# Two attention layers, then a routed mixture-of-experts feed-forward phase

A Trainium2 kernel in raw Bass, and a series of changes to it. Each change is traced through the code, then its result is given.

The attention part walks every compute engine through the same list of steps, with eight runs made of two layers of four batches. For each slot `score` writes query-key products into a ring of PSUM banks, the scalar engine writes their exponentials into `prob`, the vector engine or GpSimd masks those that need it, and `weigh` accumulates the value products of a query tile in `ps_v[q % 2]`. A finished tile is copied to `sums` at step `last_of[q] + PV_LAG`, then turned, divided, turned again, projected and added to `x` at the steps listed in `stages_of_end`. The next units' projections are prepared beside this, in `ps_v` banks that `spare_bank` lends between tiles, or for the last unit in bank 5 of `ps_s`. Counting semaphores such as `exped`, `weighed` and `post`, together with the `reader` entry of each bank, order the engines; an expert phase follows.

## The inputs

The reference program's inputs, by name, type and shape:

~~~text
L0_attn_hidden: float32 [4, 1024, 128]
L0_attn_norm1_w: float32 [128]
L0_attn_norm2_w: float32 [128]
L0_attn_g_wq: float32 [128, 128]
L0_attn_g_kv_down: float32 [128, 32]
L0_attn_g_k_up: float32 [32, 32]
L0_attn_g_v_up: float32 [32, 32]
L0_attn_g_wo: float32 [128, 128]
L0_attn_l_wq: float32 [128, 128]
L0_attn_l_wk: float32 [128, 32]
L0_attn_l_wv: float32 [128, 32]
L0_attn_l_wo: float32 [128, 128]
L0_ffn_sg_w: float32 [256, 128]
L0_ffn_su_w: float32 [256, 128]
L0_ffn_sd_w: float32 [128, 256]
L0_ffn_router_w: float32 [8, 128]
L0_ffn_routing_bias: float32 [8]
L0_ffn_wg: float32 [8, 256, 128]
L0_ffn_wu: float32 [8, 256, 128]
L0_ffn_wd: float32 [8, 128, 256]
~~~

## The kernel

This version passes the check below. Parts that the changes do not touch are left out, as marked.

~~~python
from contextlib import ExitStack
import concourse.bass as bass
from concourse import mybir
F32 = mybir.dt.float32
U32 = mybir.dt.uint32
BF16 = mybir.dt.bfloat16
ALU = mybir.AluOpType
ACT = mybir.ActivationFunctionType
AX = mybir.AxisListType
P = 128
D = 128
HEADS, GROUPS, HD = 16, 4, 8
REP = HEADS // GROUPS
B, S = 4, 1024
TPB = S // P
TILES = B * TPB
WINDOW = 32
CT = 4
CN = CT * P
CHUNKS = TILES // CT
QK = (HEADS + GROUPS) * HD
KV = GROUPS * HD
PROJ = QK + KV
PARTS = 3
ROWS = PARTS * PARTS * HD
KPAD = 96
VW = 32
EXPERTS, FF = 8, 256
UNITS = (1 + EXPERTS) * FF // P
WEIGHTS = 2 * FF + FF // P * D
EXPERT_LOADS = 6
RMS_EPS, LN_EPS = 1e-6, 1e-5
BANK = 512
AHEAD = 2
def count(unit, per, nth):
    return (unit + AHEAD) * per + nth
def pair_count(c, par):
    return (c - par) * 8 + (AHEAD + 1) * 16
def prime(engine, semaphore, per):
    engine.nop().then_inc(semaphore, AHEAD * per)
def nth(steps, name):
    return steps.index(name) + 1
BATCH_CHUNKS = TPB // CT
PREPARE = [(0, "square"), (1, "sum"), (2, "invert"), (3, "refine"), (4, "scale", 0), (6, "scale", 1),
# ... lines 45 to 54 left out
PREPARE_STEPS = 31
RING_SLOTS, RING_BANKS = 3, 2
TILE_SLOTS = (0, 3)
PROB_SLOTS = 6
TILE_PROBS = (0, 3, 5, 8)
PROB_BANKS = PROB_SLOTS * RING_BANKS
PV_LAG = 3
LAYERS = 2
RUNS = LAYERS * B
def slots_of_run(run):
    slots = []
    if run >= B:
        for qt in range(TPB):
            slots.append([("full", run, qt, qt, g, g * BANK) for g in range(3)])
            last = [("full", run, qt, qt, 3, 0)]
            if qt:
                last.append(("corner", run, qt, qt - 1, None, BANK))
            slots.append(last)
        return slots
    for qt in range(TPB):
        for kt in [qt] + list(range(qt)):
            for first in range(0, GROUPS, RING_BANKS):
                slots.append([("full", run, qt, kt, first + k, k * BANK) for k in range(RING_BANKS)])
    return slots
STACK_DMAS = 2 * PARTS * PARTS
def attention_layers(nc, st):
    x, ident, ident_bf, eps, q_dram, k_dram = (
        st[k] for k in ("x", "ident", "ident_bf", "rms_eps", "q_dram", "k_dram"))
    slots, first_slot = [], []
    for run in range(RUNS):
        first_slot.append(len(slots))
        slots += slots_of_run(run)
    first_slot.append(len(slots))
    N = len(slots)
    QTILES = RUNS * TPB
    q_of = lambda it: it[1] * TPB + it[2]
    last_of = {}
    for n, items in enumerate(slots):
        for it in items:
            last_of[q_of(it)] = n
    L1 = first_slot[B]
    assert L1 % RING_SLOTS == 0 and L1 % PROB_SLOTS == 0
    score_bank = [n % RING_SLOTS * RING_BANKS if n < L1 else TILE_SLOTS[(n - L1) % 2] for n in range(N)]
    prob_bank = [n % PROB_SLOTS * RING_BANKS if n < L1 else TILE_PROBS[(n - L1) % 4] for n in range(N)]
    score_ring = [RING_SLOTS if n < L1 else len(TILE_SLOTS) for n in range(N)]
    prob_ring = [PROB_SLOTS if n < L1 else len(TILE_PROBS) for n in range(N)]
    order = [q_of(it) for items in slots for it in items]
    weighed_upto = [sum(len(items) for items in slots[:n + 1]) for n in range(N)]
    tile_weighed = [len(order) - order[::-1].index(q) for q in range(QTILES)]
    run_weighed = [weighed_upto[first_slot[run + 1] - 1] for run in range(RUNS)]
    pool_masks, dve_masks, pool_upto, dve_upto = {}, {}, [], []
    for n, items in enumerate(slots):
        diagonal = [it for it in items if it[0] == "full" and it[2] == it[3]]
        if n >= L1 and (n - L1) % 2:
            pool_masks[n] = items
        elif diagonal:
            dve_masks[n] = diagonal
        pool_upto.append(sum(len(m) for m in pool_masks.values()))
        dve_upto.append(len(dve_masks))
    first_weighed = [min(n for n in range(N) if q_of(slots[n][0]) == q) + 1 + PV_LAG for q in range(QTILES)]
    stages_of_end, added_step = [], []
    for q in range(QTILES):
        pause = 2 if q < B * TPB and 3 <= q % TPB < TPB - 1 else 1
        begin = max(last_of[q] + PV_LAG + pause, added_step[-1] if q else 0)
        stages_of_end.append([begin, begin + pause, begin + 2 * pause])
        added_step.append(begin + 2 * pause)
    assert all(added_step[q] < first_weighed[q + 2] for q in range(QTILES - 2))
    def spare_bank(unit, step):
        if unit == RUNS - 1:
            return 2
        done = sum(added < step for added in added_step)
        limit = first_weighed[done + 1] if done + 1 < QTILES else step + 2
        return (done + 1) % 2 if step + 1 < limit else None
    bank_for = {}
    def plan(unit, begin):
        stages, shift = [], 0
        for when, name, *place in sorted(PREPARE, key=lambda stage: stage[0]):
            if name in ("turn_tokens", "project", "turn_parts"):
                while spare_bank(unit, begin + when + shift) is None:
                    shift += 1
                bank_for[unit, name, *place] = spare_bank(unit, begin + when + shift)
            stages.append((begin + when + shift, name, *place))
        return stages
    plans = [plan(0, -PREPARE_STEPS - 1)]
    for unit in range(1, RUNS):
        plans.append(plan(unit, max(plans[-1][-1][0] + 1, added_step[(unit - B + 1) * TPB - 1] + 1 if unit >= B else 0)))
    beside = {}
    for unit, stages in enumerate(plans):
        for when, *stage in stages:
            beside.setdefault(when, []).append((unit, *stage))
    planned = [stages[-1][0] + 1 for stages in plans]
    STEPS_ALL = range(plans[0][0][0], max(added_step[-1], max(beside)) + 1)
    POST = ["denominators", "heads", "heads_moved", "added"]
    ROPE = ["cosine", "sine_even", "sine_odd", "values"]
    NORM = ["head_sum", "head_mean", "head_square", "head_product", "head_factor", "head_scale", "normed"]
    SUM, SPLITS = 6, 3
    def layer(run):
        return run // B
    with ExitStack() as ctx:
        def sb(name, shape, dt=F32):
            return ctx.enter_context(nc.sbuf_tensor(name, shape, dt))
        def ps(name, shape, dt=F32):
            return ctx.enter_context(nc.psum_tensor(name, shape, dt))
        def sem(name):
            return ctx.enter_context(nc.semaphore(name))
        def two(name, shape, dt=F32):
            return [sb(f"{name}{p}", shape, dt) for p in range(2)]
        qs, ks, va, vc = (st[k] for k in ("qs", "ks", "va", "vc"))
        v_all = sb("v_all", [P, TILES, KV])
        prob = sb("prob", [P, PROB_BANKS * BANK])
        sums = sb("sums", [P, REP, P])
        rden = sb("rden", [P, REP, GROUPS])
        on = sb("on", [P, GROUPS, REP, HD])
        ot = sb("ot", [P, P])
        band, edge, window = sb("band", [P, P]), sb("edge", [P, WINDOW]), sb("window", [P, P])
        ps_s = ps("ps_s", [P, RING_SLOTS * RING_BANKS * BANK])
        ps_v = [ps(f"ps_v{p}", [P, REP, P]) for p in range(2)]
        def scores_at(n, at_col, width):
            first = score_bank[n] * BANK + at_col
            return ps_s[:, first:first + width]
        def probs_at(n, at_col, width):
            first = prob_bank[n] * BANK + at_col
            return prob[:, first:first + width]
        def side(bank):
            return ps_s[:, 5 * BANK:6 * BANK] if bank == 2 else ps_v[bank][:].rearrange("p r n -> p (r n)")
        def side_tokens(unit, c):
            return side(bank_for[unit, "turn_tokens", c])
        def side_projected(unit, c, h):
            return side(bank_for[unit, "project", c, h]).rearrange("p (t d) -> p t d", t=2)
        def side_parts(unit, c, h):
            return side(bank_for[unit, "turn_parts", c, h]).bitcast(BF16).rearrange("p (t i n) -> p t i n", t=2, n=P)
# ... lines 186 to 205 left out
        head_squared, head_logged, head_inverted, norm, rest_ready, split, turned, parts_out = (
            sem(n) for n in ("head_squared", "head_logged", "head_inverted", "norm", "rest_ready", "split",
                             "turned", "parts_out"))
        def after(engine, semaphore, value):
            if value > 0:
                engine.wait_ge(semaphore, value)
        def post_value(q, name):
            return q * len(POST) + nth(POST, name)
        def chunk_of(unit, c):
            return unit * BATCH_CHUNKS + c
        def rope_value(k, h, name):
            return (2 * k + h) * len(ROPE) + nth(ROPE, name)
        def norm_value(k, name):
            return k * len(NORM) + nth(NORM, name)
        def heads(ap):
            return ap.rearrange("p (n d) -> p n d", d=HD)
        def tiles_of(unit, c=None):
            first = unit % B * TPB
            return slice(first, first + TPB) if c is None else slice(first + c * CT, first + (c + 1) * CT)
        def at_every_step(attend, stages):
            for step in STEPS_ALL:
                attend(step)
                for unit, name, *where in beside.get(step, []):
                    if name in stages:
                        stages[name](unit, *where)
        block = ctx.enter_context(nc.Block())
        @block.sync
        def _(sp):
            def store(unit, c):
                k = chunk_of(unit, c)
                sp.wait_ge(parts_out, 4 * (k + 1))
                part_of = slice(c * CN, (c + 1) * CN)
                sp.dma_start(q_dram[unit, :, :, part_of].rearrange("i r n -> r i n"), zq[c][:]
                             ).then_inc(stored[c], 16)
                sp.dma_start(k_dram[unit, :, part_of], zk[:]).then_inc(stored[c], 16)
            def load_stacks(run):
# ... lines 242 to 244 left out
                if run >= 2:
                    sp.wait_ge(weighed, run_weighed[run - 2])
                for i in range(PARTS):
                    for j in range(PARTS):
# ... lines 249 to 253 left out
            def copy_corners(run):
                sp.wait_ge(values, run + 1)
                for g in range(GROUPS):
                    sp.dma_start(vc[run % 2][g * WINDOW:(g + 1) * WINDOW, :, g, :],
                                 va[run % 2][P - WINDOW:P, :, g, :]).then_inc(corners[run % 2], 16)
            def load_experts():
                for name in ("weights", "w_router", "bias", "rank", "multiples", "numbers"):
# ... lines 261 to 268 left out
            for run in range(RUNS):
                free = max(planned[run], first_slot[run - 1] + PV_LAG if run >= 2 else 0)
                transfers.append((free, 1, load_stacks, (run,)))
                if run >= B:
                    transfers.append((free, 2, copy_corners, (run,)))
            transfers.append((planned[1], 3, load_experts, ()))
            for _, _, transfer, where in sorted(transfers, key=lambda t: t[:2]):
                transfer(*where)
            sp.wait_ge(rows_cleared, 16)
        @block.gpsimd
        def _(pool):
            def scale(unit, c):
                k = chunk_of(unit, c)
                pool.wait_ge(summed, SUM * (unit + 1))
                after(pool, xt_turned, k)
                pool.tensor_tensor(xn[:], x[:, tiles_of(unit, c), :],
                                   rstd[:, c * CT:(c + 1) * CT].unsqueeze(2).to_broadcast([P, CT, D]),
                                   ALU.mult).then_inc(xn_ready, 1)
            def add(unit, c):
                k = chunk_of(unit, c)
                pool.wait_ge(rope, rope_value(k, 1, "sine_odd"))
                after(pool, norm, norm_value(k - 1, "normed"))
                pool.tensor_tensor(roped[:], tcos[:], tsin[:], ALU.add).then_inc(roped_ready, 1)
            def square_heads(unit, c):
                k = chunk_of(unit, c)
                pool.wait_ge(roped_ready, k + 1)
                after(pool, split, SPLITS * (k - 1))
                pool.tensor_tensor(sqh[c], roped[:], roped[:], ALU.mult).then_inc(head_squared, 1)
            def rest(unit, c):
                pool.wait_ge(split, SPLITS * chunk_of(unit, c) + 1)
                pool.tensor_tensor(sqh[c], sqh[c], part[0][:], ALU.subtract).then_inc(rest_ready, 1)
            def copy_values(run):
                par = run % 2
                pool.wait_ge(rope, rope_value(chunk_of(run, 1), 1, "values"))
                if run >= 2:
                    pool.wait_ge(weighed, run_weighed[run - 2])
                if run >= B + 2:
                    pool.wait_ge(corners[par], GROUPS * 16 * ((run - B) // 2))
                pool.tensor_copy(va[par][:, :, :, 0:HD],
                                 v_all[:, tiles_of(run), :].rearrange("p t (g d) -> p t g d", d=HD)
                                 ).then_inc(values, 1)
            for m in (band, window, edge):
                pool.memset(m[:], 1.0).then_inc(masks_made, 1)
            pool.wait_ge(masks_made, 3)
            for m in (band, window):
                pool.affine_select(out=m[:], in_=m[:], compare_op=ALU.is_ge, fill=0.0, base=0,
                                   pattern=[[1, P]], channel_multiplier=-1).then_inc(masks_made, 1)
            pool.wait_ge(masks_made, 5)
            pool.affine_select(out=window[:], in_=window[:], compare_op=ALU.is_ge, fill=0.0, base=WINDOW - 1,
                               pattern=[[-1, P]], channel_multiplier=1).then_inc(masks_made, 1)
            for g in range(GROUPS):
                pool.wait_ge(masks_made, 6 + g)
                rows = edge[g * WINDOW:(g + 1) * WINDOW, :]
                pool.affine_select(out=rows, in_=rows, compare_op=ALU.is_gt, fill=0.0, base=0,
                                   pattern=[[-1, WINDOW]], channel_multiplier=1).then_inc(masks_made, 1)
            pool.wait_ge(masks_made, 6 + GROUPS)
            copy_step = {max(planned[run], first_slot[run - 1] + PV_LAG if run >= 2 else 0): run
                         for run in range(RUNS)}
            def attend(step):
                if step - 1 in pool_masks:
                    n = step - 1
                    pool.wait_ge(exped, n + 1)
                    for it in pool_masks[n]:
                        full = it[0] == "full"
                        mask, width = (window, P) if full else (edge, WINDOW)
                        region = probs_at(n, it[5], REP * width).rearrange("p (r q) -> p r q", r=REP)
                        pool.tensor_tensor(region, region, mask[:].unsqueeze(1).to_broadcast([P, REP, width]),
                                           ALU.mult).then_inc(masked, 1)
                if step in copy_step:
                    copy_values(copy_step[step])
            at_every_step(attend, {"scale": scale, "add": add, "square_heads": square_heads, "rest": rest})
        @block.scalar
        def _(act):
            def square(unit):
                if unit < B:
                    act.wait_ge(st["x_loaded"][unit], 16)
                else:
                    act.wait_ge(post, post_value((unit - B + 1) * TPB - 1, "added"))
                after(act, split, 2 * SPLITS * unit)
                act.activation(sq, x[:, tiles_of(unit), :], ACT.Square).then_inc(squared, 1)
            def invert(unit):
                act.wait_ge(summed, SUM * unit + 2)
                after(act, xn_ready, 2 * unit)
                act.activation(rstd[:], mean[:], ACT.Ln).then_inc(logged, 1)
                act.wait_ge(logged, unit + 1)
                act.activation(rstd[:], rstd[:], ACT.Exp, scale=-0.5).then_inc(inverted, 1)
            def move_tokens(unit, c):
                k = chunk_of(unit, c)
                act.wait_ge(xt_turned, k + 1)
                after(act, projected, 2 * (k - 1))
                act.activation(xt[c][:], side_tokens(unit, c), ACT.Copy, scale=st["norm_w"][layer(unit)][:]
                               ).then_inc(xt_ready, 1)
            def invert_heads(unit, c):
                k = chunk_of(unit, c)
                act.wait_ge(norm, norm_value(k, "head_mean"))
                act.activation(hi[:], hs[:], ACT.Ln).then_inc(head_logged, 1)
                act.wait_ge(head_logged, k + 1)
                act.activation(hi[:], hi[:], ACT.Exp, scale=-0.5).then_inc(head_inverted, 1)
            def move_parts(unit, c, h):
                k = chunk_of(unit, c)
                act.wait_ge(turned, 2 * k + h + 1)
                after(act, stored[c], 32 * unit)
                after(act, stored[1 - c], 32 * (unit + c))
                act.activation(zq[c][:].rearrange("p i (t n) -> p t i n", n=P)[:, 2 * h:2 * h + 2],
                               side_parts(unit, c, h)[:, :, 0:PARTS, :], ACT.Copy).then_inc(parts_out, 1)
                act.activation(zk[:].rearrange("p (t n) -> p t n", n=P)[:, 2 * h:2 * h + 2],
                               side_parts(unit, c, h)[0:PARTS * KV, :, PARTS, :], ACT.Copy).then_inc(parts_out, 1)
            def attend(step):
                for q in range(B * TPB, QTILES):
                    if last_of[q] + PV_LAG == step:
                        act.wait_ge(weighed, tile_weighed[q])
                        act.wait_ge(sums_turned, q)
                        act.activation(sums[:], ps_v[q % 2][:], ACT.Copy).then_inc(sums_out, 1)
                if not 0 <= step < N:
                    return
                act.wait_ge(scored, step + 1)
                if step >= prob_ring[step]:
                    act.wait_ge(weighed, weighed_upto[step - prob_ring[step]])
                width = sum(REP * (P if it[0] == "full" else WINDOW) for it in slots[step])
                act.activation(probs_at(step, 0, width), scores_at(step, 0, width), ACT.Exp,
                               scale=HD ** -0.5).then_inc(exped, 1)
            nc.scalar.preload_act_table_set("natural_log_exp_and_others")
            at_every_step(attend, {"square": square, "invert": invert, "move_tokens": move_tokens,
                                   "invert_heads": invert_heads,
                                   "move_parts": move_parts})
        @block.vector
        def _(dve):
            def sum_squares(unit):
                dve.wait_ge(squared, unit + 1)
                dve.tensor_reduce(mean[:], sq, AX.X, ALU.add).then_inc(summed, 1)
                dve.wait_ge(summed, SUM * unit + 1)
                dve.tensor_scalar(mean[:], mean[:], 1.0 / D, RMS_EPS, ALU.mult, ALU.add).then_inc(summed, 1)
            def refine(value, of, spare, semaphore, done):
# ... lines 402 to 409 left out
            def refine_tokens(unit):
                dve.wait_ge(inverted, unit + 1)
                refine(rstd[:], mean[:], spare[:], summed, SUM * unit + 2)
            def rotate(unit, c, h):
                k = chunk_of(unit, c)
                dve.wait_ge(projected, 2 * k + h + 1)
                after(dve, roped_ready, k)
                if unit >= B:
                    dve.wait_ge(values, unit - B + 1)
# ... lines 419 to 428 left out
                for to in range(2):
                    dve.tensor_tensor(out[:, :, :, :, to], half[:, :, :, :, 1 - to],
                                      sn[:, :, :, to].unsqueeze(2).to_broadcast([P, 2, QK // HD, HD // 2]),
                                      ALU.mult).then_inc(rope, 1)
                at_tile = unit % B * TPB + tile
                dve.tensor_copy(v_all[:, at_tile:at_tile + 2, :], side_projected(unit, c, h)[:, :, QK:PROJ]).then_inc(rope, 1)
            def sum_heads(unit, c):
                k = chunk_of(unit, c)
                dve.wait_ge(head_squared, k + 1)
                dve.tensor_reduce(hs[:], heads(sqh[c]), AX.X, ALU.add).then_inc(norm, 1)
                dve.wait_ge(norm, norm_value(k, "head_sum"))
                dve.tensor_scalar(hs[:], hs[:], 1.0 / HD, RMS_EPS, ALU.mult, ALU.add).then_inc(norm, 1)
# ... lines 441 to 448 left out
            def part1(unit, c):
                k = chunk_of(unit, c)
                dve.wait_ge(norm, norm_value(k, "normed"))
                after(dve, turned, 2 * k)
                dve.tensor_copy(part[0][:], sqh[c]).then_inc(split, 1)
            def part23(unit, c):
                k = chunk_of(unit, c)
                dve.wait_ge(rest_ready, k + 1)
                dve.tensor_copy(part[1][:], sqh[c]).then_inc(split, 1)
                dve.wait_ge(split, SPLITS * k + 2)
                dve.tensor_tensor(part[2][:], sqh[c], part[1][:], ALU.subtract).then_inc(split, 1)
            def sums_of(q):
                dve.wait_ge(weighed, tile_weighed[q])
                after(dve, sums_turned, q)
                dve.tensor_copy(sums[:], ps_v[q % 2][:]).then_inc(sums_out, 1)
            def heads_of(q):
                dve.wait_ge(sums_turned, q + 1)
                by_group = ps_v[q % 2][:].rearrange("p r (g v) -> p r g v", v=VW)
                dve.reciprocal(rden[:], by_group[:, :, :, HD]).then_inc(post, 1)
# ... lines 468 to 471 left out
            def move_heads(q):
                dve.wait_ge(heads_turned, q + 1)
                dve.tensor_copy(ot[:], ps_v[q % 2][:, 0, :]).then_inc(post, 1)
            def add_tokens(q):
                dve.wait_ge(y_ready, q + 1)
                at_tile = q % TILES
                tile = x[:, at_tile:at_tile + 1, :]
                dve.tensor_tensor(tile, tile, ps_v[q % 2][:, 1:2, :], ALU.add).then_inc(post, 1)
            def mask_slot(n):
                dve.wait_ge(exped, n + 1)
                at_col, width = dve_masks[n][0][5], len(dve_masks[n]) * REP
                mask = window if dve_masks[n][0][1] >= B else band
                region = probs_at(n, at_col, width * P).rearrange("p (r q) -> p r q", q=P)
                dve.tensor_tensor(region, region, mask[:].unsqueeze(1).to_broadcast([P, width, P]),
                                  ALU.mult).then_inc(masked_dve, 1)
            dve.wait_ge(masks_made, 6 + GROUPS)
            work = {}
            for q in range(QTILES):
                turn_at, heads_at, add_at = stages_of_end[q]
                work.setdefault(add_at, []).append((0, add_tokens, q))
                if q < B * TPB:
                    work.setdefault(last_of[q] + PV_LAG, []).append((2, sums_of, q))
                work.setdefault(turn_at, []).append((3, heads_of, q))
                work.setdefault(heads_at, []).append((3, move_heads, q))
            for n in dve_masks:
                work.setdefault(n + 1, []).append((1, mask_slot, n))
            def attend(step):
                for _, do, which in sorted(work.get(step, []), key=lambda w: (w[0], w[2])):
                    do(which)
            at_every_step(attend, {"sum": sum_squares, "refine": refine_tokens, "rotate": rotate, "sum_heads": sum_heads,
                                   "normalise": normalise, "part1": part1, "part23": part23})
        @block.tensor
        def _(pe):
            reader = [None, None, (exped, L1)]
            def wait_for_reader(bank):
                if reader[bank]:
                    pe.wait_ge(*reader[bank])
            def turn_tokens(unit, c):
                k = chunk_of(unit, c)
# ... lines 511 to 526 left out
            def turn_parts(unit, c, h):
                k = chunk_of(unit, c)
                pe.wait_ge(split, SPLITS * (k + 1))
                wait_for_reader(bank_for[unit, "turn_parts", c, h])
                for t in range(2):
                    at_col = (2 * h + t) * QK
                    for i in range(PARTS):
                        pe.transpose(side_parts(unit, c, h)[:, t, i, :], part[i][:, at_col:at_col + HEADS * HD], ident_bf[:])
                        last = pe.transpose(side_parts(unit, c, h)[i * KV:(i + 1) * KV, t, PARTS, :],
                                            part[i][:, at_col + HEADS * HD:at_col + QK], ident_bf[:])
                last.then_inc(turned, 1)
                reader[bank_for[unit, "turn_parts", c, h]] = (parts_out, 2 * (2 * k + h + 1))
            def score(n):
                run = slots[n][0][1]
                par = run % 2
                if n == first_slot[run]:
                    pe.wait_ge(stacks[par], (run // 2 + 1) * STACK_DMAS * 16)
                after(pe, exped, n - score_ring[n] + 1)
                for kind, _, qt, kt, g, at_col in slots[n]:
                    if kind == "full":
                        last = pe.matmul(scores_at(n, at_col, REP * P).rearrange("p (r q) -> p r q", q=P),
                                         ks[par][:, g, kt * P:(kt + 1) * P],
                                         qs[par][:, g * REP:(g + 1) * REP, qt * P:(qt + 1) * P],
                                         start=True, stop=True)
                        continue
                    for h in range(GROUPS):
                        last = pe.matmul(scores_at(n, at_col, REP * WINDOW)[h * WINDOW:(h + 1) * WINDOW, :].rearrange(
                                             "p (r q) -> p r q", r=REP),
                                         ks[par][:, h, (kt + 1) * P - WINDOW:(kt + 1) * P],
                                         qs[par][:, h * REP:(h + 1) * REP, qt * P:qt * P + WINDOW],
                                         start=True, stop=True)
                last.then_inc(scored, 1)
            def weigh(m):
                run = slots[m][0][1]
                par = run % 2
                if m == first_slot[run]:
                    pe.wait_ge(values, run + 1)
                    if run >= B:
                        pe.wait_ge(corners[par], GROUPS * 16 * ((run - B) // 2 + 1))
                pe.wait_ge(exped, m + 2)
                after(pe, masked, pool_upto[m + 1])
                after(pe, masked_dve, dve_upto[m + 1])
                for n, it in [(n, it) for n in (m, m + 1) for it in slots[n]]:
                    kind, _, qt, kt, g, at_col = it
                    q = q_of(it)
                    first = kt == qt
                    if first and g == 0:
                        wait_for_reader(q % 2)
                    if kind == "full":
                        pe.matmul(ps_v[q % 2][g * VW:(g + 1) * VW, :, :], va[par][:, kt, g, :],
                                  probs_at(n, at_col, REP * P).rearrange("p (r q) -> p r q", q=P),
                                  start=first, stop=(qt == 0 if run >= B else kt == max(qt - 1, 0))
                                  ).then_inc(weighed, 1)
                        continue
                    for h in range(GROUPS):
                        last = pe.matmul(ps_v[q % 2][h * VW:(h + 1) * VW, :, 0:WINDOW], vc[par][:, kt, h, :],
                                         probs_at(n, at_col, REP * WINDOW).rearrange(
                                             "p (r q) -> p r q", r=REP), start=False, stop=True)
                    last.then_inc(weighed, 1)
            def turn_sums(q):
                pe.wait_ge(sums_out, q + 1)
                for r in range(REP):
                    last = pe.transpose(ps_v[q % 2][:, r, :], sums[:, r, :], ident[:])
                last.then_inc(sums_turned, 1)
            def turn_heads(q):
                pe.wait_ge(post, post_value(q, "heads"))
                pe.transpose(ps_v[q % 2][:, 0, :], on[:].rearrange("p g r d -> p (g r d)"), ident[:]
                             ).then_inc(heads_turned, 1)
            def project_heads(q):
                pe.wait_ge(post, post_value(q, "heads_moved"))
                pe.matmul(ps_v[q % 2][:, 1, :], ot[:], st["wo"][q // (B * TPB)][:], start=True, stop=True
                          ).then_inc(y_ready, 1)
                reader[q % 2] = (post, post_value(q, "added"))
            turn_at, heads_at, project_at = ({stages[k]: q for q, stages in enumerate(stages_of_end)}
                                             for k in range(3))
            def attend(step):
                if step in project_at:
                    project_heads(project_at[step])
                if 0 <= step < N:
                    score(step)
                if 0 <= step - PV_LAG < N and (step - PV_LAG) % 2:
                    weigh(step - PV_LAG - 1)
                if step in turn_at:
                    turn_sums(turn_at[step])
                if step in heads_at:
                    turn_heads(heads_at[step])
            pe.wait_ge(st["padded"], 4 * 16)
            at_every_step(attend, {"turn_tokens": turn_tokens, "project": project_tokens, "turn_parts": turn_parts})
HALVES = 2
HT = TILES // HALVES
HC = CHUNKS // HALVES
BLOCKS = 2 * HT + EXPERTS
PAIRS = HALVES * BLOCKS // 2
SHARED = HT // 2
FIRST_ROUTED, FIRST_LAST = SHARED, SHARED + PAIRS
ALL_PAIRS = FIRST_LAST + SHARED
SCAN = 8
RING = 4
LOOPS = {SHARED + 6: 5}
BEGIN_AT = {c: -10 + c for c in range(HC)} | dict(zip(range(HC, CHUNKS), (0, 1, 3, 4)))
PICK_AT = {0: {"logit": -4, "first": -3, "second": -3, "ranks": -2, "slots": -2, "blocks": -1, "weights": -1},
           1: {"logit": 7, "first": 8, "second": 9, "ranks": 10, "slots": 11, "blocks": 12, "weights": 13}}
END_AT = {f: SHARED + 26 + 4 * f for f in range(HC)} | dict(zip(range(HC, CHUNKS), (53, 56, 58, 60)))
STEPS = range(-10, 64)
def at_every_step(engine, work, load=None, take=None):
    step = STEPS[0]
    while step in STEPS:
# ... lines 634 to 645 left out
        else:
            work(step, 0)
            step += 1
def at(table, step, after=0):
    return [c for c, begin in table.items() if begin + after == step]
def expert_phase(nc, ins, out, st):
    x, ident = st["x"], st["ident"]
    weights, w_router, bias, rank = (st[k] for k in ("weights", "w_router", "bias", "rank"))
    R_DVE = ["sum", "mean", "center"]
    R_VAR = ["var", "var_eps"]
    P_DVE = ["logit", "one_plus", "prob", "top1", "is1", "place1", "first1", "pick1", "others",
# ... lines 657 to 660 left out
    F_DVE = ["weighted1", "sum1", "weighted2", "sum2", "mean", "center", "var", "var_eps", "result"]
    with ExitStack() as ctx:
        def sb(name, shape, dt=F32):
            return ctx.enter_context(nc.sbuf_tensor(name, shape, dt))
        def ps(name, shape, dt=F32):
            return ctx.enter_context(nc.psum_tensor(name, shape, dt))
        def sem(name):
            return ctx.enter_context(nc.semaphore(name))
# ... lines 669 to 702 left out
        y_rows = nc.dram_tensor("y_rows", [HALVES * BLOCKS * P, D], F32).ap()
# ... lines 704 to 718 left out
        def picked(h, name):
            return h * len(P_DVE) + nth(P_DVE, name)
        def routed(pair):
            return FIRST_ROUTED <= pair < FIRST_LAST
        def first_tile(pair):
            return 2 * pair if pair < SHARED else 2 * (pair - PAIRS)
        def ring_value(m, i):
            return (m // RING) * 16 + 32 + i * (16 // RING)
# ... lines 727 to 757 left out
            def scale(c):
                p = c % 2
                pool.wait_ge(r_var, count(c, len(R_VAR), nth(R_VAR, "var_eps")))
                pool.tensor_tensor(rstd[p][:], var[p][:], half[:], ALU.pow).then_inc(r_rstd, 1)
                pool.wait_ge(r_rstd, c + 1)
                pool.tensor_tensor(token[:, c * CT:(c + 1) * CT, :], centered[p][:],
                                   rstd[p][:].unsqueeze(2).to_broadcast([P, CT, D]), ALU.mult).then_inc(r_token, 1)
# ... lines 765 to 784 left out
            def end_power(f):
                pool.wait_ge(f_dve, count(f, len(F_DVE), nth(F_DVE, "var_eps")))
                pool.tensor_tensor(end_rstd[f % 2][:], end_var[f % 2][:], half[:], ALU.pow).then_inc(f_rstd, 1)
# ... lines 788 to 798 left out
        def _(act):
# ... lines 800 to 806 left out
            def silu(n, i, p):
                act.wait_ge(gates, count(n + i, 1, 1))
                act.wait_ge(hiddens, count(n + i, 1, -1))
                act.activation(gated[p][:], ps_gu[p][:, :, 0:FF], ACT.Silu).then_inc(silus, 1)
            def move_rows(m, i, p):
                act.wait_ge(rows_turned, count(m + i, 1, 1 + RING))
                act.wait_ge(gates, count(m + i, 1, FIRST_ROUTED - 1))
                act.activation(rows_t[p][:].rearrange("p (t n) -> p t n", n=P), ps_x[:, 0:2, :], ACT.Copy
                               ).then_inc(rows_moved, 1)
            def move_hidden(n, i, p):
                act.wait_ge(h_turned, count(n + i, 1, 1))
                act.wait_ge(downs, count(n + i, 1, -1))
                act.activation(hidden_t[p][:], ps_h[:], ACT.Copy).then_inc(h_moved, 1)
            def store_y(m, i):
                act.wait_ge(y_out, count(m + i, 1, FIRST_ROUTED + 1))
                act.dma_start(y_rows[bass.ds((m + i) * (2 * P), 2 * P), :].rearrange("(t p) d -> p t d", p=P),
                              y[m % RING][:]).then_inc(y_stored[m % RING], 16)
            def work(step, i):
                if 0 <= step < ALL_PAIRS:
                    silu(step, i, step % 2)
# ... lines 827 to 851 left out
        def _(dve):
# ... lines 853 to 859 left out
            def multiply(n, i, p):
                dve.wait_ge(silus, count(n + i, 1, 1))
                dve.wait_ge(h_turned, count(n + i, 1, -1))
                dve.tensor_tensor(hidden[p][:], ps_gu[p][:, :, FF:2 * FF], gated[p][:], ALU.mult
                                  ).then_inc(hiddens, 1)
# ... lines 865 to 875 left out
                def __init__(self, steps, semaphore, value):
                    self.steps, self.semaphore, self.value = steps, semaphore, value
                def __call__(self, name, instruction, *operands):
                    before = self.value(nth(self.steps, name) - 1)
                    if not isinstance(before, int) or before:
                        dve.wait_ge(self.semaphore, before)
                    instruction(*operands).then_inc(self.semaphore, 1)
            def center(step, total, to):
                step("mean", dve.tensor_reduce, total[:], to[:], AX.X, ALU.add)
                step("center", dve.scalar_tensor_tensor, to[:], total[:].unsqueeze(2).to_broadcast([P, CT, D]),
                     -1.0 / D, to[:], ALU.mult, ALU.add)
            def variance(step, squares, var):
                step("var", dve.tensor_reduce, var[:], squares[:], AX.X, ALU.add)
                step("var_eps", dve.tensor_scalar, var[:], var[:], 1.0 / D, LN_EPS, ALU.mult, ALU.add)
# ... lines 890 to 956 left out
            def combine(f, p):
                step = Steps(F_DVE, f_dve, lambda n: count(f, len(F_DVE), n))
                chunk = bass.ds((f) * CT, CT)
                dve.wait_ge(gathered[p], (f // 2 + 1) * 2 * CT * 16)
                dve.wait_ge(y_out, count(2 * f + 1 + (PAIRS if f >= HC else 0), 1, 1))
                for n in range(2):
                    g = gathered_y[p][n][:].rearrange("p (t d) -> p t d", d=D)
# ... lines 964 to 967 left out
                center(step, end_total[p], ending[p])
            def work(step, i):
                if 0 <= step < ALL_PAIRS:
                    multiply(step, i, step % 2)
# ... lines 972 to 1001 left out
        def _(pe):
# ... lines 1003 to 1008 left out
            def load_weights(step, i):
                m = step - FIRST_ROUTED + i
                pe.load(ahead, table[0:1, bass.ds((m - 2) * 2, len(ahead))])
            def take_weights(step):
                for k in range(RING + 2):
                    weights_at[step - 2 + k] = [pe.snap(r, min_val=0, max_val=EXPERTS * WEIGHTS)
                                                for r in ahead[2 * k:2 * k + 2]]
# ... lines 1016 to 1049 left out
            def turn_hidden(n, i, p):
# ... lines 1051 to 1055 left out
                last.then_inc(h_turned, 1)
            def work(step, i):
                if 0 <= step < ALL_PAIRS:
                    if step == 0:
# ... lines 1060 to 1095 left out
def setup_phase(nc, ins, st):
    with ExitStack() as ctx:
        down_t = ctx.enter_context(nc.sbuf_tensor("down_t", [32, D], F32))
        up = ctx.enter_context(nc.sbuf_tensor("up", [32, 2 * KV], F32))
        ps_w = ctx.enter_context(nc.psum_tensor("ps_w", [P, 2 * KV], F32))
        loaded, latent_loaded, made, folded = (
            ctx.enter_context(nc.semaphore(n)) for n in ("loaded", "latent_loaded", "made", "folded"))
# ... lines 1103 to 1116 left out
        def _(sp):
            sp.dma_start(down_t[:], ins["g_kv_down_t"]).then_inc(latent_loaded, 16)
            sp.dma_start(up[:], ins["g_kv_up"]).then_inc(latent_loaded, 16)
            for b in range(B):
                tiles = slice(b * TPB, (b + 1) * TPB)
                sp.dma_start(st["x"][:, tiles, :], st["hidden_tiles"][:, tiles, :]).then_inc(st["x_loaded"][b], 16)
# ... lines 1123 to 1151 left out
        def _(pe):
            pe.wait_ge(latent_loaded, 32)
            pe.matmul(ps_w[:], down_t[:], up[:], start=True, stop=True).then_inc(folded, 1)
        @block.vector
        def _(dve):
            dve.wait_ge(folded, 1)
            dve.tensor_copy(st["wall"][0][:, D:PROJ], ps_w[:]).then_inc(folded, 1)
            dve.wait_ge(folded, 2)
def program(nc, ins, out):
    with ExitStack() as ctx:
        def sb(name, shape, dt=F32):
            return ctx.enter_context(nc.sbuf_tensor(name, shape, dt))
# ... lines 1164 to 1173 left out
        st.update(
            weights=sb("weights", [P, (1 + EXPERTS) * WEIGHTS]),
            multiples=sb("multiples", [P, HT]), numbers=sb("numbers", [P, BLOCKS]), zeros=sb("zeros", [P, D]),
            expert_ins=ins, x_loaded=[ctx.enter_context(nc.semaphore(f"x_in_batch{b}")) for b in range(B)],
            padded=ctx.enter_context(nc.semaphore("padded")),
            x_rows=nc.dram_tensor("x_rows", [HALVES * BLOCKS * P, D], F32).ap(),
            w_router=sb("w_router", [P, EXPERTS]), bias=sb("bias", [P, EXPERTS]), rank=sb("rank", [P, EXPERTS]),
            experts_loaded=ctx.enter_context(nc.semaphore("experts_loaded")),
            hidden_tiles=ins["hidden"].rearrange("b (t p) d -> p (b t) d", p=P))
        with ExitStack() as both:
            st.update(
                qs=[both.enter_context(nc.sbuf_tensor(f"qs{p}", [KPAD, HEADS, S], BF16)) for p in range(2)],
                ks=[both.enter_context(nc.sbuf_tensor(f"ks{p}", [KPAD, GROUPS, S], BF16)) for p in range(2)],
                va=[both.enter_context(nc.sbuf_tensor(f"va{p}", [P, TPB, GROUPS, VW], F32)) for p in range(2)],
                vc=[both.enter_context(nc.sbuf_tensor(f"vc{p}", [P, TPB, GROUPS, VW], F32)) for p in range(2)],
                q_dram=nc.dram_tensor("q_parts", [RUNS, PARTS, HEADS * HD, S], BF16).ap(),
                k_dram=nc.dram_tensor("k_parts", [RUNS, PARTS * KV, S], BF16).ap())
# ... lines 1191 to 1193 left out
def rotary(base):
    import numpy as np
    inv_freq = np.float32(1.0) / np.float32(base) ** (np.arange(0, HD, 2, dtype=np.float32) / np.float32(HD))
    angle = np.arange(S, dtype=np.float32)[:, None] * inv_freq[None, :].astype(np.float32)
    cos, sin = np.cos(angle), np.sin(angle)
    return np.repeat(cos, 2, axis=1), np.stack([-sin, sin], axis=-1).reshape(S, HD)
def kernel(**inputs):
# ... lines 1201 to 1206 left out
    def slices(shared, routed):
        return np.concatenate([shared[None], routed]).transpose(2, 0, 1)
# ... lines 1209 to 1223 left out
    ins = {k[3:]: nc.dram_tensor(k, v.shape, mybir.dt.from_np(v.dtype), kind="ExternalInput").ap()
           for k, v in arrays.items()}
    out = nc.dram_tensor("out", (B, S, D), F32, kind="ExternalOutput").ap()
# ... lines 1227 to 1229 left out
~~~

## The check

Each version is built for the chip and then run in the instruction-level simulator with its race detector on. The run must end, and the outputs must be finite and agree with the reference within bounds. A version can fail by a data race (a PSUM bank conflict among them), a semaphore race, a deadlock, NaN or inf, wrong values, a read of memory that it has not written, or a refusal by the build. The simulator fills memory that was never written with NaN and refuses most reads of bytes that still belong to an earlier tile.

## Change 1, to the kernel above

~~~diff
--- before.py
+++ after.py
@@ -374,10 +374,10 @@
                 act.activation(zk[:].rearrange("p (t n) -> p t n", n=P)[:, 2 * h:2 * h + 2],
                                side_parts(unit, c, h)[0:PARTS * KV, :, PARTS, :], ACT.Copy).then_inc(parts_out, 1)
             def attend(step):
-                for q in range(B * TPB, QTILES):
+                for q in range(QTILES):
                     if last_of[q] + PV_LAG == step:
                         act.wait_ge(weighed, tile_weighed[q])
-                        act.wait_ge(sums_turned, q)
+                        after(act, sums_turned, q)
                         act.activation(sums[:], ps_v[q % 2][:], ACT.Copy).then_inc(sums_out, 1)
                 if not 0 <= step < N:
                     return
@@ -489,8 +489,6 @@
             for q in range(QTILES):
                 turn_at, heads_at, add_at = stages_of_end[q]
                 work.setdefault(add_at, []).append((0, add_tokens, q))
-                if q < B * TPB:
-                    work.setdefault(last_of[q] + PV_LAG, []).append((2, sums_of, q))
                 work.setdefault(turn_at, []).append((3, heads_of, q))
                 work.setdefault(heads_at, []).append((3, move_heads, q))
             for n in dve_masks:
~~~

The change has the scalar engine copy `ps_v` into `sums` for every query tile, where the vector engine's `sums_of` did so in the first layer. Two things are to be checked: whether the new wait on `weighed`, ahead of the same step's exponential, closes no cycle with `score` and `weigh`, and whether `sums` is rewritten only after `turn_sums` has read its previous tile.

The copy for tile `q` sits at step s = `last_of[q] + PV_LAG`. `last_of[q]` is odd in the first layer, so `pe` issues the tile's last pair, `weigh(s - 4)`, in its own step s, right after `score(s)`. For the second tile s is 8 and the wait is for 12: `score(8)` and `weigh(4)` both ask `exped` for 6, and the scalar engine issued that exponential in step 5. `weigh(4)` also asks `masked_dve` for 4, which `mask_slot(3)` gives in step 4. Neither `score(8)` nor `weigh(4)` needs the exponential of step 8. In the first layer only a run's tile 0 meets `wait_for_reader` in this pair; `spare_bank` lends its bank only while `step + 1 < limit`, two steps or more ahead of the pair, and the diff moves no planned step.

`sums` now has one writer, behind `after(act, sums_turned, q)`. `turn_sums` increments on its last transpose, and the Trainium skill's TensorE page has matmuls complete in program order, so count q means tile q - 1 was read. The closest case in the first layer is a run's last tile: in the first run `turn_sums` is at step 75, the next copy at 76. `turn_sums` waits for this copy, and `heads_of` for `turn_sums`, so the bank has one user at a time.

Verdict: it passes the check.

Result: the version passed the check.

## Change 2, to the kernel above

~~~diff
--- before.py
+++ after.py
@@ -105,7 +105,7 @@
     pool_masks, dve_masks, pool_upto, dve_upto = {}, {}, [], []
     for n, items in enumerate(slots):
         diagonal = [it for it in items if it[0] == "full" and it[2] == it[3]]
-        if n >= L1 and (n - L1) % 2:
+        if n % 2 and (n >= L1 or diagonal):
             pool_masks[n] = items
         elif diagonal:
             dve_masks[n] = diagonal
~~~

The change moves the diagonal slots with odd numbers in the first layer from `dve_masks` to `pool_masks`, leaving the loop that applies them as it was. Two things are to be checked: whether the mask the `pool_masks` loop picks for a full item suits the first layer's attention, and whether `pool_upto` and `dve_upto` make `weigh` wait for each moved slot's `masked` increments.

The loop over `pool_masks[n]` sets `mask, width = (window, P) if full else (edge, WINDOW)` for any slot. `band` keeps query minus key at 0 or more; `window` is cut again with `base=WINDOW - 1` and keeps differences 0 to 31. `mask_slot` shows what the first layer needs: `window if dve_masks[n][0][1] >= B else band`. A tile's diagonal pair starts at an even slot, and its odd slot holds groups 2 and 3, heads 8 to 15. Those heads now get `window` in runs 0 to 3: the last query of a tile keeps 32 of its 128 diagonal keys, while the key tiles before it stay whole.

Each moved slot has two items; the loop increments `masked` once per item and `pool_upto` adds `len(m)`, 2. `dve_upto` no longer counts the slot. `weigh(0)` waits for `masked` 2 and `masked_dve` 1, both reached. The order is right, but half of the first layer's heads attend to a truncated diagonal tile.

Verdict: it gives wrong values.

Result: the version gave wrong values.

~~~text
output 0 (4, 1024, 128): relative error 2.992e-01 (under 2e-2 is asked for); farthest at (3, 109, 73): 0.11208922415971756 for 4.231024265289307
~~~

## Change 3, to the kernel above

~~~diff
--- before.py
+++ after.py
@@ -93,11 +93,15 @@
         for it in items:
             last_of[q_of(it)] = n
     L1 = first_slot[B]
-    assert L1 % RING_SLOTS == 0 and L1 % PROB_SLOTS == 0
     score_bank = [n % RING_SLOTS * RING_BANKS if n < L1 else TILE_SLOTS[(n - L1) % 2] for n in range(N)]
     prob_bank = [n % PROB_SLOTS * RING_BANKS if n < L1 else TILE_PROBS[(n - L1) % 4] for n in range(N)]
-    score_ring = [RING_SLOTS if n < L1 else len(TILE_SLOTS) for n in range(N)]
-    prob_ring = [PROB_SLOTS if n < L1 else len(TILE_PROBS) for n in range(N)]
+    banks_of = [-(-(slots[n][-1][-1] + 1) // BANK) for n in range(N)]
+    def last_before(bank):
+        def overlap(m, n):
+            return bank[m] < bank[n] + banks_of[n] and bank[n] < bank[m] + banks_of[m]
+        return [max((m for m in range(max(n - 2 * PROB_SLOTS, 0), n) if overlap(m, n)), default=None)
+                for n in range(N)]
+    score_before, prob_before = last_before(score_bank), last_before(prob_bank)
     order = [q_of(it) for items in slots for it in items]
     weighed_upto = [sum(len(items) for items in slots[:n + 1]) for n in range(N)]
     tile_weighed = [len(order) - order[::-1].index(q) for q in range(QTILES)]
@@ -114,11 +118,10 @@
     first_weighed = [min(n for n in range(N) if q_of(slots[n][0]) == q) + 1 + PV_LAG for q in range(QTILES)]
     stages_of_end, added_step = [], []
     for q in range(QTILES):
-        pause = 2 if q < B * TPB and 3 <= q % TPB < TPB - 1 else 1
+        pause = 2 if q < B * TPB and q % TPB >= 3 else 1
         begin = max(last_of[q] + PV_LAG + pause, added_step[-1] if q else 0)
         stages_of_end.append([begin, begin + pause, begin + 2 * pause])
         added_step.append(begin + 2 * pause)
-    assert all(added_step[q] < first_weighed[q + 2] for q in range(QTILES - 2))
     def spare_bank(unit, step):
         if unit == RUNS - 1:
             return 2
@@ -382,8 +385,8 @@
                 if not 0 <= step < N:
                     return
                 act.wait_ge(scored, step + 1)
-                if step >= prob_ring[step]:
-                    act.wait_ge(weighed, weighed_upto[step - prob_ring[step]])
+                if prob_before[step] is not None:
+                    act.wait_ge(weighed, weighed_upto[prob_before[step]])
                 width = sum(REP * (P if it[0] == "full" else WINDOW) for it in slots[step])
                 act.activation(probs_at(step, 0, width), scores_at(step, 0, width), ACT.Exp,
                                scale=HD ** -0.5).then_inc(exped, 1)
@@ -541,7 +544,8 @@
                 par = run % 2
                 if n == first_slot[run]:
                     pe.wait_ge(stacks[par], (run // 2 + 1) * STACK_DMAS * 16)
-                after(pe, exped, n - score_ring[n] + 1)
+                if score_before[n] is not None:
+                    pe.wait_ge(exped, score_before[n] + 1)
                 for kind, _, qt, kt, g, at_col in slots[n]:
                     if kind == "full":
                         last = pe.matmul(scores_at(n, at_col, REP * P).rearrange("p (r q) -> p r q", q=P),
~~~

The change derives the waits before `scores_at` and `probs_at` writes from bank overlap, extends the `pause` of 2 to each first-layer run's last tile, and drops three asserted conditions. Two things are to be checked: whether `score_before` and `prob_before` cover every earlier user of the banks, and whether the first `weigh` of tile `q + 2` follows tile `q`'s last use of `ps_v[q % 2]`.

A first-layer slot takes two banks, so `score_before[n]` is n - 3 and `prob_before[n]` is n - 6, the old rings. At `L1` = 288 the layout changes: slot 288 writes score banks 0 to 2, last used by slot 286, and prob banks 0 to 2, last used by slot 283. `exped` and `weighed` rise in slot order, so waiting for the latest overlapping slot covers all older ones.

Tile 7 ends at slot 71; with `pause` 2 its stages are 76, 78 and 80. `weigh(74)`, the first of tile 9, writes `ps_v[1]` in step 78, yet `project_heads(7)` sets `reader[1]` only in step 80. `spare_bank` offers bank 1 up to step 58, bank 0 from 65 to 74, and no bank in 59 to 64 or 75 to 80, so `wait_for_reader(1)` finds the entry already met at step 60. The `masked_dve` wait reaches `mask_slot(75)`, issued in step 76 ahead of `heads_of(7)`. Nothing orders `dve.reciprocal(rden[:], by_group[:, :, :, HD])` before the matmul. The Trainium skill's PSUM page calls two engines in one bank and quadrant at once a collision.

Verdict: it fails with a data race.

Result: the version failed with a data race.

~~~text
PsumBankConflict: PSUM bank conflict (core 0): PE WRITE(ps_v1) and the earlier DVE READ(ps_v1) both use PSUM bank 7, partitions 0-31, and nothing orders them: the earlier instruction is DVE instruction #182 and engine PE is only synchronized with DVE instructions through #180. Two engines may not access one 2048-byte PSUM bank within the same 32-partition quadrant at the same time, reads included and whether or not their bytes overlap (here partitions 0-127 on DVE and 0-31 on PE): the bank is one single-ported RAM per partition and the hardware does not arbitrate. On trn2 the NEFF runs to completion and NRT reports TRAINIUM_NC_ERROR_TYPE_PSUM_COLLISION (NRT_EXEC_COMPLETED_WITH_ERR, code 1004), a colliding read can return corrupted data and a colliding Activation or DVE write is mostly dropped; measured for every pairing of a PE write, an Activation read or write and a DVE read or write in one block, clean across quadrants and across banks. Order the two with a semaphore wait, or put them on different banks. (neuron-cc's scheduler fences such pairs, in a pass concourse does not run; Tile serializes the accesses to each PSUM bank.)
[cut]
~~~
